# A fifth resident buffer for the gate weights, made from dead regions of SBUF, with the pair-output tiles moved and the weight loads reordered

A Trainium2 kernel in raw Bass, reviewed for correctness before it was run.

## The reference

~~~python
import numpy as np
import jax
import jax.numpy as jnp
def _softmax(x, axis=-1):
    return jax.nn.softmax(x, axis=axis)
def _gelu(x):
    return jax.nn.gelu(x, approximate=True)
def _silu(x):
    return jax.nn.silu(x)
def _sigmoid(x):
    return jax.nn.sigmoid(x)
def _layernorm(x, axis=-1, eps=1e-05):
    m = jnp.mean(x, axis=axis, keepdims=True)
    v = jnp.var(x, axis=axis, keepdims=True)
    return (x - m) / jnp.sqrt(v + eps)
def _scatter_add(tgt, idx, src, axis=0):
    return tgt.at[idx].add(src)
def _segment_sum(src, seg, n):
    return jax.ops.segment_sum(src, seg, n)
kernel_name = 'mk_seq_preln_d1_jaxref_r4_f49497'
def setup_inputs(seed: int=0):
    np.random.seed(seed)
    _w = jnp.asarray
    def _L0_attn_setup():
        import jax, jax.numpy as jnp
        import numpy as np
        D_MODEL = 512
        GN_EPS = 1e-05
        key = jax.random.key(seed)
        ks = jax.random.split(key, 6)
        B, T, D = (4, 512, D_MODEL)
        s = 1.0 / np.sqrt(D)
        return {'x': jax.random.normal(ks[0], (B, T, D), dtype=jnp.float32), 'Wr': jax.random.normal(ks[1], (D, D), dtype=jnp.float32) * s, 'Wk': jax.random.normal(ks[2], (D, D), dtype=jnp.float32) * s, 'Wv': jax.random.normal(ks[3], (D, D), dtype=jnp.float32) * s, 'Wo': jax.random.normal(ks[4], (D, D), dtype=jnp.float32) * s, 'decay': jnp.ones((D,), dtype=jnp.float32) * 0.99, 'gn_weight': jnp.ones((D,), dtype=jnp.float32), 'gn_bias': jnp.zeros((D,), dtype=jnp.float32)}
    _L0_attn_in = _L0_attn_setup()
    def _L0_ffn_setup():
        import jax, jax.numpy as jnp
        import numpy as np
        E = 64
        K = 4
        H = 512
        I = 384
        C = 64
        B, S = (1, 512)
        key = jax.random.key(seed)
        ks = jax.random.split(key, 8)
        sh = 1.0 / np.sqrt(H).astype(np.float32)
        si = 1.0 / np.sqrt(I).astype(np.float32)
        return {'x': jax.random.normal(ks[0], (B, S, H), jnp.float32), 'w_router': jax.random.normal(ks[1], (E, H), jnp.float32) * sh, 'w_gate': jax.random.normal(ks[2], (E, H, I), jnp.float32) * sh, 'w_up': jax.random.normal(ks[3], (E, H, I), jnp.float32) * sh, 'w_down': jax.random.normal(ks[4], (E, I, H), jnp.float32) * si, 'w_sh_gate': jax.random.normal(ks[5], (H, I), jnp.float32) * sh, 'w_sh_up': jax.random.normal(ks[6], (H, I), jnp.float32) * sh, 'w_sh_down': jax.random.normal(ks[7], (I, H), jnp.float32) * si}
    _L0_ffn_in = _L0_ffn_setup()
    _d = {'L0_attn_x': _L0_attn_in['x'], 'L0_attn_Wr': _L0_attn_in['Wr'], 'L0_attn_Wk': _L0_attn_in['Wk'], 'L0_attn_Wv': _L0_attn_in['Wv'], 'L0_attn_Wo': _L0_attn_in['Wo'], 'L0_attn_decay': _L0_attn_in['decay'], 'L0_attn_gn_weight': _L0_attn_in['gn_weight'], 'L0_attn_gn_bias': _L0_attn_in['gn_bias'], 'L0_ffn_w_router': _L0_ffn_in['w_router'], 'L0_ffn_w_gate': _L0_ffn_in['w_gate'], 'L0_ffn_w_up': _L0_ffn_in['w_up'], 'L0_ffn_w_down': _L0_ffn_in['w_down'], 'L0_ffn_w_sh_gate': _L0_ffn_in['w_sh_gate'], 'L0_ffn_w_sh_up': _L0_ffn_in['w_sh_up'], 'L0_ffn_w_sh_down': _L0_ffn_in['w_sh_down']}
    _x0 = _d['L0_attn_x']
    _d['L0_attn_x'] = jax.random.normal(jax.random.fold_in(jax.random.key(seed), 1), (2, 1024, 512), dtype=_x0.dtype)
    del _x0
    return _d
def reference(L0_attn_x, L0_attn_Wr, L0_attn_Wk, L0_attn_Wv, L0_attn_Wo, L0_attn_decay, L0_attn_gn_weight, L0_attn_gn_bias, L0_ffn_w_router, L0_ffn_w_gate, L0_ffn_w_up, L0_ffn_w_down, L0_ffn_w_sh_gate, L0_ffn_w_sh_up, L0_ffn_w_sh_down):
    def _L0_attn_ref(x, Wr, Wk, Wv, Wo, decay, gn_weight, gn_bias):
        import jax, jax.numpy as jnp
        import numpy as np
        D_MODEL = 512
        GN_EPS = 1e-05
        B, T, D = x.shape
        r = jax.nn.sigmoid(jnp.einsum('btd,ed->bte', x, Wr))
        k = jnp.einsum('btd,ed->bte', x, Wk)
        v = jnp.einsum('btd,ed->bte', x, Wv)
        d = jax.nn.sigmoid(decay)
        log_decay = jnp.log(jnp.clip(d, 1e-07, None))
        pos = jnp.arange(T, dtype=x.dtype)
        scale = jnp.exp(pos[:, None] * log_decay[None, :])
        scaled = k * v / jnp.clip(scale, 1e-10, None)[None]
        state = jnp.cumsum(scaled, axis=1) * scale[None]
        out = r * state
        mean = jnp.mean(out, axis=(1, 2), keepdims=True)
        var = jnp.mean(jnp.square(out - mean), axis=(1, 2), keepdims=True)
        normed = (out - mean) * jax.lax.rsqrt(var + GN_EPS)
        normed = normed * gn_weight + gn_bias
        return jnp.einsum('btd,ed->bte', normed, Wo)
    def _L0_ffn_ref(x, w_router, w_gate, w_up, w_down, w_sh_gate, w_sh_up, w_sh_down):
        import jax, jax.numpy as jnp
        import numpy as np
        E = 64
        K = 4
        H = 512
        I = 384
        C = 64
        B, S = (1, 512)
        b, s, h = x.shape
        xf = x.reshape(-1, h)
        T = xf.shape[0]
        P = T * K
        logits = xf @ w_router.T
        top_vals, top_idx = jax.lax.top_k(logits, K)
        w_tok = jax.nn.softmax(top_vals.astype(jnp.float32), axis=-1)
        e_flat = top_idx.reshape(-1)
        tok_flat = jnp.repeat(jnp.arange(T), K)
        w_flat = w_tok.reshape(-1)
        order = jnp.argsort(e_flat)
        tok_s = tok_flat[order]
        w_s = w_flat[order]
        counts = jnp.zeros((E,), jnp.int32).at[e_flat].add(1)
        offsets = jnp.cumsum(counts) - counts
        pos = offsets[:, None] + jnp.arange(C)[None, :]
        valid = jnp.arange(C)[None, :] < counts[:, None]
        pos_c = jnp.clip(pos, 0, P - 1)
        tok_ec = tok_s[pos_c]
        w_ec = jnp.where(valid, w_s[pos_c], 0.0)
        x_ec = xf[tok_ec]
        g = jax.nn.silu(jnp.einsum('ech,ehi->eci', x_ec, w_gate))
        u = jnp.einsum('ech,ehi->eci', x_ec, w_up)
        y = jnp.einsum('eci,eih->ech', g * u, w_down)
        contrib = (y * w_ec[..., None]).reshape(-1, h)
        combined = jnp.zeros_like(xf).at[tok_ec.reshape(-1)].add(contrib)
        sg = jax.nn.silu(xf @ w_sh_gate)
        su = xf @ w_sh_up
        combined = combined + sg * su @ w_sh_down
        return combined.reshape(b, s, h)
    x = L0_attn_x
    x = x + _L0_attn_ref(_layernorm(x, axis=-1), L0_attn_Wr, L0_attn_Wk, L0_attn_Wv, L0_attn_Wo, L0_attn_decay, L0_attn_gn_weight, L0_attn_gn_bias)
    x = x + _L0_ffn_ref(_layernorm(x, axis=-1), L0_ffn_w_router, L0_ffn_w_gate, L0_ffn_w_up, L0_ffn_w_down, L0_ffn_w_sh_gate, L0_ffn_w_sh_up, L0_ffn_w_sh_down)
    return x
_drawn_inputs = setup_inputs
def setup_inputs(seed=0):
    import zlib
    import numpy as np
    out = dict(_drawn_inputs(seed))
    spreads = {'L0_attn_decay': (0.9900000095367432, 0.2),
     'L0_attn_gn_weight': (1.0, 0.2),
     'L0_attn_gn_bias': (0.0, 0.1)}
    factors = {}
    for name, (base, spread) in spreads.items():
        noise = np.random.default_rng([zlib.crc32(name.encode()), seed]).standard_normal(out[name].shape)
        drawn = base * np.exp(spread * noise) if base else spread * noise
        out[name] = jnp.asarray(drawn.astype(out[name].dtype))
    for name, factor in factors.items():
        out[name] = (out[name] * factor).astype(out[name].dtype)
    return out
~~~

## The kernel before

This version passed the check below.

Parts that the change does not touch are left out, as marked.

~~~python
from contextlib import ExitStack
import concourse.bass as bass
from concourse import mybir
F32 = mybir.dt.float32
F32R = mybir.dt.float32r
U32 = mybir.dt.uint32
I32 = mybir.dt.int32
BF16 = mybir.dt.bfloat16
ALU = mybir.AluOpType
ACT = mybir.ActivationFunctionType
AX = mybir.AxisListType
P = 128
SEQS, T, D = 2, 1024, 512
TOKENS = SEQS * T
KC = D // P
TILES = T // P
HALF = 512
STEPS = KC * T // HALF
E, TOPK, I, C = 64, 4, 384, 64
IC = I // P
ROW = D + E
LN_EPS = 1e-5
SENTINEL, TAKEN = -3.0e38, -3.3e38
NORMS = 2 * TILES + 1
MEMBER = 4096.0
GROUPS = E // 4
W = KC * I
SLOTS = 3
PIECES = 2
FILL = 2 * PIECES * 16
ADD = 16
LEAD = 4
TAIL = 3
SHARED = TOKENS // P - LEAD
LATE = TOKENS // P - LEAD
FIRST = 3
def moe_block(nc, x, wr, wk, wv, wo, decay, gn_w, gn_b, w_router, w_gate, w_up, w_down,
              sh_gate, sh_up, sh_down, out):
    xw_dram = nc.dram_tensor("xw_dram", [TOKENS, ROW], F32, kind="Internal").ap()
    xt_dram = nc.dram_tensor("xt_dram", [TOKENS // P, P, D], F32, kind="Internal").ap()
    with ExitStack() as ctx:
        def sem(name):
            return ctx.enter_context(nc.semaphore(name))
        def sem2(name):
            return [sem(f"{name}{u}") for u in range(2)]
        bank = [ctx.enter_context(nc.psum_tensor(f"bank{i}", [P, 512], F32)) for i in range(8)]
        ps_r, ps_k, ps_v, ps_t = bank[0:2], bank[2:4], bank[4:6], bank[6:8]
# ... lines 48 to 50 left out
        start = (nc.sbuf_base + 63) // 64 * 64
        top = [start]
        def room(size):
            at = top[0]
            top[0] += size
            return at
        def tile(name, shape, dt=F32, at=None):
            size = 4
            for n in shape[1:]:
                size *= n
            return nc.alloc_sbuf_tensor_at(name, shape, dt, offset=room((size + 31) // 32 * 32) if at is None else at)
        K4 = 4 * T
        ident = tile("ident", [P, P])
# ... lines 64 to 68 left out
        gnw_sb, gnb_sb = tile("gnw_sb", [P, KC]), tile("gnb_sb", [P, KC])
        ramp_at = room(HALF * 4)
        ramp = tile("ramp", [P, HALF], at=ramp_at)
        router_sb = tile("router_sb", [P, KC, E])
        wo_at = room(2 * KC * D * 4)
        wo_hi, wo_lo = (tile(f"wo_{n}", [P, KC, D], F32R, at=wo_at + i * KC * D * 4) for i, n in enumerate(("hi", "lo")))
        row_w, row_b = tile("row_w", [P, D]), tile("row_b", [P, D])
        w_at = [room(2 * 3 * W * 4) for _ in range(2)]
        assert 3 * 2 * KC * P == 2 * W
        w_parts = tile("w_parts", [P, KC, 3, 2, KC, P], F32R, at=w_at[0])
        w_hi, w_lo = ([w_parts[:, :, i, side, :, :] for i in range(3)] for side in range(2))
        ring_at = w_at[0] + 16 * K4
        RING = 4
        ring = [tile(f"ring{i}", [P, D], at=ring_at + i * 2048) for i in range(RING)]
        assert ring_at + RING * 2048 <= top[0]
        xhi_at = room(4 * K4)
        x_at = (xhi_at, w_at[0] + 12 * K4)
        x_hi, x_lo = ([tile(f"x_{part}{h}", [P, KC, HALF], F32R, at=x_at[h] + side * 2 * K4) for h in range(2)]
                      for side, part in enumerate(("hi", "lo")))
        scale_at, inv_at, out_at = room(4 * K4), room(4 * K4), room(8 * K4)
        scale, inv = tile("scale", [P, KC, T], at=scale_at), tile("inv", [P, KC, T], at=inv_at)
        out_hi, out_lo = (tile(f"out_{n}", [P, KC, T], F32R, at=out_at + i * 4 * K4) for i, n in enumerate(("hi", "lo")))
        raw = [tile(f"{n}_raw", [P, KC, D], at=out_at + i * 2 * K4) for i, n in enumerate(("wr", "wv", "wk", "wo"))]
        rx_at, vx_at, st_at = room(K4), room(K4), room(K4)
        r_sb = [tile(f"r_sb{u}", [P, HALF], at=rx_at + u * 2048) for u in range(2)]
# ... lines 94 to 97 left out
        pos_i = tile("pos_i", [P, T], I32, at=st_at)
        xin_at, xn_at, xw_at = room(K4), room(K4), room(K4)
        xin = [tile(f"xin{u}", [P, D], at=a) for u, a in enumerate((xin_at, xin_at + 2048, st_at + 2048))]
        xn = [tile(f"xn{u}", [P, D], at=xn_at + u * 2048) for u in range(2)]
        kv = tile("kv", [P, HALF], at=xw_at)
        x2_second = tile("x2_second", [P, TILES, D], at=inv_at)
        x2 = [ring[n % RING] for n in range(TILES)] + [x2_second[:, n, :] for n in range(TILES)]
        xw_spots = [xw_at, xw_at + 2048, vx_at, vx_at + 2048]
        xw_ring = [tile(f"xw_ring{i}", [P, D], at=a) for i, a in enumerate(xw_spots)]
        xw = [xw_ring[n % 4] for n in range(TILES)] + [tile(f"xw{n}", [P, D], at=(xin_at if n < 2 else scale_at) + n * 2048) for n in range(TILES)]
        xwT_ring = [tile(f"xwT{i}", [P, KC, P], at=a) for i, a in enumerate((rx_at, rx_at + 2048, vx_at, vx_at + 2048))]
        xwT_late = [tile(f"xwT_late{i}", [P, KC, P], at=(wo_at + 4 * ROW * 4, wo_at + 2 * ROW * 4, wo_at + 2 * ROW * 4 + 2048, st_at)[i]) for i in range(4)]
        xwT = [xwT_ring[n % 2] for n in range(TILES)] + xwT_ring + xwT_late
        stats = tile("stats", [P, 6])
        mv = [tile(f"mv{u}", [P, 2]) for u in range(4)]
        var_eps = [tile(f"var_eps{u}", [P, 1]) for u in range(4)]
        rstd = [tile(f"rstd{u}", [P, 1]) for u in range(4)]
        neg_mean = [tile(f"neg_mean{u}", [P, 1]) for u in range(4)]
        shift = [tile(f"shift{u}", [P, 1]) for u in range(4)]
        gstats = tile("gstats", [P, STEPS, 6])
        gmv = tile("gmv", [P, 2])
        gtmp = tile("gtmp", [P, 4])
        grstd, grow = tile("grstd", [P, 1]), tile("grow", [P, 1])
        logits_at = room(TILES * (E + 4) * 4)
        logits = tile("logits", [P, TILES, E + 4], at=logits_at)
        top8 = tile("top8", [P, TILES, 8])
        pick8 = tile("pick8", [P, TILES, 8])
        mask = tile("mask", [P, TILES, E], BF16, at=xn_at)
        wgt = tile("wgt", [P, TILES, E], at=xn_at + 2048)
        wsum = tile("wsum", [P, TILES, 1])
        key = tile("key", [P, HALF + C])
        best = tile("best", [P, C])
        cand = tile("cand", [E, 2 * C], at=xin_at + 1024)
        slots = tile("slots", [E, C], at=xin_at + 512)
        bump = tile("bump", [E, C], at=xin_at + 768)
        tok2 = tile("tok2", [E, 2, C], at=xin_at)
        pair_idx = tile("pair_idx", [P, E // 2], U32)
        pair_tok = tile("pair_tok", [P, E // 2])
        midx = [[tile(f"midx{r}{u}", [P, 1], U32) for u in range(2)] for r in range(3)]
        tok_col = [tile(f"tok_col{u}", [P, 1]) for u in range(2)]
        twice = tile("twice", [P, 1])
        wcol = [[tile(f"wcol{r}{u}", [P, 1]) for u in range(2)] for r in range(3)]
        arena_end = top[0]
        top[0] = xhi_at
        sh_sb = tile("sh_sb", [P, 3, W])
        xT = tile("xT", [P, KC, P], at=xn_at + 2048)
        xS = [tile(f"xS{r}", [P, KC, P], at=wo_at + 4 * ROW * 4 + W * 4 + r * 2048) for r in range(2)]
        assert 4 * ROW * 4 + W * 4 + 2 * 2048 <= 2 * KC * D * 4 + 2 * D * 4
        sg, gu = ([tile(f"{name}{n}", [P, I], at=None if n < 1 else xw_at + i * I * 4) for n in range(2)]
                  for i, name in enumerate(("sg", "gu")))
        guT = [tile(f"guT{n}", [P, IC, P], at=None if n < 1 else st_at + 2048) for n in range(2)]
        y, y_low = tile("y", [P, D], F32R, at=ramp_at), tile("y_low", [P, D], F32R, at=logits_at)
        ym = [tile(f"ym{u}", [P, D]) for u in range(2)]
        same_at = [room(P * 4) for _ in range(2)]
        same = [tile(f"same{u}", [P, P], F32R, at=a) for u, a in enumerate(same_at)]
        same_whole = [tile(f"same_whole{u}", [P, P], at=a) for u, a in enumerate(same_at)]
        y_whole = tile("y_whole", [P, D], at=ramp_at)
        shared_tok = tile("shared_tok", [P, C])
        yS = tile("yS", [P, 3, D], at=vx_at)
        assert st_at == vx_at + K4
        extra_at = inv_at + (LATE - TILES) * 2048 - 2 * W * 4
        assert top[0] <= extra_at
        extra = [[tile(f"extra{k}{e}", [P, W], at=a) for e, a in enumerate(places)]
                 for k, places in enumerate(((extra_at, extra_at + W * 4), (xin_at, wo_at + 4 * ROW * 4)))]
        assert W * 4 <= 3 * 2048
        w_at.append(out_at)
        assert out_at + 2 * 3 * W * 4 <= vx_at
        w_sb = [tile(f"w_sb{n}", [P, 3, 2, W], at=a) for n, a in enumerate(w_at)]
        xg = [[tile(f"xg{r}{u}", [P, ROW], at=wo_at + (2 * r + u) * ROW * 4) for u in range(2)] for r in range(2)]
        ctx.enter_context(nc.sbuf_tensor("arena", [P, (arena_end - nc.sbuf_base + 3) // 4], F32))
        def place(p, k):
            return p % (SLOTS + 1 if k < 2 else SLOTS)
        def uses(p, k):
            return p // (SLOTS + 1 if k < 2 else SLOTS)
        def matrix(p, e, k):
            return extra[k][e][:, :] if place(p, k) == SLOTS else w_sb[place(p, k)][:, k, e, :]
        def pair_bank(j, u):
            return ps_d[j == GROUPS - 1 and u == 1]
        def has_shared(j):
            return j == 0 or FIRST <= j < FIRST + SHARED
        def item(j):
            return LEAD + j - FIRST if j else TAIL
        def in_parts(j, u):
            return has_shared(j + u)
        def gate_up(p, e, k):
            return matrix(p, e, k).rearrange("p (c n) -> p c n", c=KC)
        def down(p, e):
            return matrix(p, e, 2).rearrange("p (c n) -> p c n", c=IC)
        sh_gu = [sh_sb[:, w, :].rearrange("p (c n) -> p c n", c=KC) for w in range(2)]
        sh_dn = sh_sb[:, 2, :].rearrange("p (c n) -> p c n", c=IC)
        def fill_matrix(eng, p, k, experts=range(2)):
            for e in experts:
                src = (w_gate, w_up, w_down)[k][p * 2 + e].rearrange("(p c) n -> p (c n)", p=P)
                for h in range(PIECES):
                    cols = slice(h * W // PIECES, (h + 1) * W // PIECES)
                    eng.dma_start(matrix(p, e, k)[:, cols], src[:, cols]).then_inc(w_full[k][place(p, k)], 16)
        def chunk(ap, c, n=KC):
            return ap.rearrange("p (m c) -> p c m", c=n)[:, c, :]
        BATCHES = range(FIRST + 2, FIRST + SHARED, 3)
        def landed(j, u):
            return (2 * j + 1 + u + sum(b < j + u for b in BATCHES)) * ADD
        def turned_stores(i):
            return 16 * len(range(i, LATE, 4))
        def need(eng, s, v):
            if v > 0:
                eng.wait_ge(s, v)
        dec_in, vectors_in = sem("dec_in"), sem("vectors_in")
        raw_in = [sem(f"raw_in{i}") for i in range(4)]
        router_in = sem("router_in")
        sh_full = sem("sh_full")
        ident_steps = sem("ident_steps")
        const_ready = sem("const_ready")
        setup = sem("setup")
        power_ready, inv_made = sem("power_ready"), sem("inv_made")
# ... lines 212 to 229 left out
        gmean_ready = sem("gmean_ready")
        stat_done = sem("stat_done")
        outhi_done, outlo_done = sem("outhi_done"), sem("outlo_done")
        row_ready = sem("row_ready")
        xrow_done = sem("xrow_done")
        y_ready = sem("y_ready")
        x2_done, xw_ready = sem("x2_done"), sem("xw_ready")
        xw_turned, xwT_ready = sem("xw_turned"), sem("xwT_ready")
        logit_ready, logit_copied = sem("logit_ready"), sem("logit_copied")
        x2_stored, xw_stored, xwT_stored = ([sem(f"{n}{i}") for i in range(4)] for n in ("x2_stored", "xw_stored", "xwT_stored"))
        mask_ready, diff_ready, wgt_ready = sem("mask_ready"), sem("diff_ready"), sem("wgt_ready")
        exp_done = sem("exp_done")
        wgt_stored = sem("wgt_stored")
        late_stored = sem("late_stored")
        masked, sums_ready = sem("masked"), sem("sums_ready")
        mask_turned, keys_made = sem("mask_turned"), sem("keys_made")
        best_ready, best_moved = sem("best_ready"), sem("best_moved")
        tok_ready, tok_turned, idx_ready = sem("tok_ready"), sem("tok_turned"), sem("idx_ready")
        w_full = [[sem(f"w_full{k}_{i}") for i in range(SLOTS + (k < 2))] for k in range(3)]
        xg_full = [sem2(f"xg_full{r}") for r in range(2)]
        xg_turned, xT_ready, wcol_ready = sem2("xg_turned"), sem2("xT_ready"), sem2("wcol_ready")
        xS_full = [sem(f"xS_full{r}") for r in range(2)]
        g_ready, u_ready, sg_ready, gu_ready, gu_turned, guT_ready, d_ready = (
            [sem(f"{n}{u}") for u in range(3)]
            for n in ("g_ready", "u_ready", "sg_ready", "gu_ready", "gu_turned", "guT_ready", "d_ready"))
        y_out, ylow_ready, ym_ready, yS_ready = sem2("y_out"), sem2("ylow_ready"), sem2("ym_ready"), sem("yS_ready")
        tok_col_ready, tok_row_ready = sem2("tok_col_ready"), sem2("tok_row_ready")
        same_ready, midx_ready, m_ready = sem2("same_ready"), sem2("midx_ready"), sem2("m_ready")
        pair_tok_ready = sem("pair_tok_ready")
        added = sem("added")
        def xin_place(n):
            if n < TILES and n not in (4, 5):
                i = n % 6
                return ring[i], ring_full[i], 16 * (n // 6 + 1)
            if n < TILES:
                return xin[n % 2], xin_full[n % 2], 16
            i, u = divmod(n - TILES, 3)
            return xin[u], xin_full[u], 16 * (i + 1 + (u < 2))
        def xc_place(n):
            i = n % RING if n < TILES else (n - TILES) // 2
            before = 2 if i < 2 else 1
            return x2[n], ring_full[i], 16 * (before + (n // RING if n < TILES else TILES // RING) + 1)
        def tile_part(x, n):
            h, i = divmod(n % TILES, TILES // 2)
            return x[h][:, :, i * P:(i + 1) * P]
        def split(ap, k):
            return ap[:, k, :].rearrange("p (c m) -> p c m", m=P)
        def turned_after(s):
            return {0: (4,), 1: (5, 6), 2: (7,)}.get(s, ())
        class Steps:
            def __init__(self, eng, s):
                self.eng, self.s, self.base, self.n = eng, s, 0, 0
            def then(self, ins, apart=False):
                self.n += 1
                ins.then_inc(self.s, 1)
                self.eng.wait_ge(self.s, self.base + self.n)
                if apart:
                    self.eng.nop(nofuse=True)
        block = ctx.enter_context(nc.Block())
        @block.sync
        def _(sp):
            def load_x(n, place):
                dst, full, _ = place(n)
                sp.dma_start(dst[:, :], x[n * P:(n + 1) * P, :]).then_inc(full, 16)
            def load_matrix(p, k):
                if k < 2 and p > SLOTS:
                    sp.wait_ge((g_ready, u_ready)[k][p % 2], p // 2 - 1)
                fill_matrix(sp, p, k)
            def load_down(p):
                sp.wait_ge(d_ready[(p - SLOTS) % 2], (p - SLOTS) // 2 + 1)
                fill_matrix(sp, p, 2)
            def load_shared_tile(t):
                if t >= 2:
                    sp.wait_ge(u_ready[2], t + LEAD - 1)
                sp.dma_start(xS[t % 2][:, :, :].rearrange("p c t -> p (c t)"),
                             xt_dram[t]).then_inc(xS_full[t % 2], 16)
            for n in range(2):
                load_x(n, xin_place)
            for n in range(2, 4):
                load_x(n, xin_place)
            for i, w in enumerate((wr, wv, wk)):
                sp.dma_start(raw[i][:, :, :], w.rearrange("(p c) n -> p c n", c=KC)).then_inc(raw_in[i], 16)
            sp.dma_start(gnw_sb[:, :], gn_w.rearrange("(c p) -> p c", p=P), allow_slow_non_contiguous=True).then_inc(vectors_in, 16)
            sp.dma_start(gnb_sb[:, :], gn_b.rearrange("(c p) -> p c", p=P), allow_slow_non_contiguous=True).then_inc(vectors_in, 16)
            sp.dma_start(raw[3][:, :, :], wo.rearrange("(c p) n -> p c n", p=P)).then_inc(raw_in[3], 16)
# ... lines 315 to 343 left out
            sp.wait_ge(k_ready, STEPS + KC)
            for k, w in enumerate((sh_gate, sh_up, sh_down)):
                sp.dma_start(sh_sb[:, k, :], w.rearrange("(p c) n -> p (c n)", p=P)).then_inc(sh_full, 16)
            for c in range(KC):
                load_second_rows(c)
                sp.wait_ge(k_ready, STEPS + KC + c + 1)
                load_matrix(c // 3, c % 3)
            load_matrix(1, 1)
            fill_matrix(sp, 1, 2, (0,))
            sp.wait_ge(y_ready, 2 * TILES)
            for k in range(2):
                load_matrix(2, k)
            sp.wait_ge(row_ready, SEQS)
            for t in range(2):
                sp.wait_ge(xwT_stored[t], 16)
                load_shared_tile(t)
            sp.wait_ge(logit_ready, 2 * TILES)
            for i in range(4):
                sp.wait_ge(xwT_stored[i], turned_stores(i))
            load_matrix(2, 2)
            for i in range(4):
                sp.wait_ge(x2_stored[i], turned_stores(i))
                sp.wait_ge(xw_stored[i], 16 * SEQS * TILES // 4)
            fill_matrix(sp, 3, 0)
            sp.wait_ge(u_ready[2], 1)
            fill_matrix(sp, 3, 1, (1,))
            sp.wait_ge(tok_turned, 1)
            fill_matrix(sp, 3, 1, (0,))
            for p in range(4, 2 * GROUPS):
                if p > 4:
                    load_down(p - 2)
                if p % 2 and 2 <= (p - 1) // 2 - FIRST < SHARED:
                    load_shared_tile((p - 1) // 2 - FIRST)
                for k in range(2):
                    load_matrix(p, k)
            load_down(2 * GROUPS - 2)
            load_down(2 * GROUPS - 1)
        @block.gpsimd
        def _(pool):
            seq = Steps(pool, pool_seq)
            pool.iota(pos_i[:, :], pattern=[[1, T]], base=0, channel_multiplier=0).then_inc(const_ready, 1)
            pool.memset(minus_half[:, :], -0.5)
            pool.memset(ident[:, :], 0.0).then_inc(ident_steps, 1)
            pool.wait_ge(ident_steps, 1)
            pool.affine_select(out=ident[:, :], in_=ident[:, :], compare_op=ALU.not_equal, fill=1.0,
                               base=0, pattern=[[-1, P]], channel_multiplier=1).then_inc(ident_steps, 1)
            norms = [0]
            def powers(count):
                for _ in range(count):
# ... lines 393 to 408 left out
            def scale_step(s):
                u, b, c = s % 2, s // STEPS, s % KC
                h = s % STEPS // KC
                t = slice(h * HALF, (h + 1) * HALF)
                pool.wait_ge(vcopy_done, s + 1)
                if b == 0:
# ... lines 415 to 418 left out
            def out_low(s):
                u, c, h = s % 2, s % KC, s % STEPS // KC
                t = slice(h * HALF, (h + 1) * HALF)
                pool.wait_ge(outhi_done, s + 1)
                pool.tensor_tensor(out_lo[:, c, t], r_sb[u][:, :], out_hi[:, c, t].bitcast(F32),
# ... lines 424 to 446 left out
            def store_weights(b):
                pool.wait_ge(wgt_ready, b + 1)
                pool.dma_start(xw_dram[b * T:(b + 1) * T, D:ROW].rearrange("(i p) e -> p i e", p=P),
                               wgt[:, :, :]).then_inc(wgt_stored, 16)
            for s in range(STEPS):
                scale_step(s)
# ... lines 453 to 509 left out
            def add_group(j):
                add_pair(j, 0, landed(j - 1, 1) if j else 0)
                if j in BATCHES:
                    pool.wait_ge(yS_ready, j - FIRST + 1 + LEAD)
                    pool.wait_ge(added, landed(j, 0))
                    pool.nop(nofuse=True)
# ... lines 516 to 518 left out
            for i in range(4):
                pool.wait_ge(xw_stored[i], 16 * SEQS * TILES // 4)
            pool.wait_ge(wgt_stored, 16 * SEQS)
            pool.wait_ge(idx_ready, 2)
            for u in range(2):
                gather(0, u)
            pool.wait_ge(u_ready[2], TAIL)
            for u in range(2):
                gather(1, u)
            for i in range(4):
                pool.wait_ge(x2_stored[i], turned_stores(i))
            for j in range(GROUPS):
                if j + 2 < GROUPS:
                    for u in range(2):
                        gather(j + 2, u)
                if j == 0:
                    pool.wait_ge(late_stored, 16 * LEAD)
                add_group(j)
            pool.wait_ge(added, landed(GROUPS - 1, 1))
        @block.scalar
        def _(act):
# ... lines 540 to 586 left out
            def turned_xw(n):
                b = n // TILES
                act.wait_ge(xw_turned, n + 1)
                if n % TILES == 0:
                    act.wait_ge(outlo_done, (b + 1) * STEPS)
                last = n - 2
                if 0 <= last < TILES - 2:
                    act.wait_ge(logit_ready, last + 1)
                    act.wait_ge(xwT_stored[last % 4], 16 * (last // 4 + 1))
                if n == TILES + 4:
                    act.wait_ge(y_ready, 2 * TILES)
# ... lines 598 to 605 left out
            def store_late(t):
                act.wait_ge(yS_ready, t + 1)
                act.dma_start(out[(LATE + t) * P:(LATE + t + 1) * P, :], x2[LATE + t][:, :]).then_inc(late_stored, 16)
            def store_turned(n):
                act.wait_ge(xwT_ready, n + 1)
# ... lines 611 to 696 left out
            def turned_tokens(j, u):
                act.wait_ge(xg_turned[u], j + 1)
                need(act, u_ready[1 - u], j + u)
                act.activation(xT[:, :, :], ps_xt[:, :].rearrange("p (c t) -> p c t", c=KC),
                               ACT.Copy).then_inc(xT_ready[u], 1)
            def silu(j, u):
                act.wait_ge(g_ready[u], j + 1)
                need(act, gu_ready[1 - u], j + u)
                act.activation(sg[0][:, :], ps_g[0][:, 0:I], ACT.Silu).then_inc(sg_ready[u], 1)
            def silu_shared(t):
                act.wait_ge(g_ready[2], t + 1)
                need(act, gu_ready[2], t)
                act.activation(sg[1][:, :], ps_g[1][:, 0:I], ACT.Silu).then_inc(sg_ready[2], 1)
            def shared_out(t):
                act.wait_ge(d_ready[2], t + LEAD + 1)
                if t >= 3 and t % 3 == 0:
                    act.wait_ge(added, landed(t + FIRST - 1, 0) + ADD)
                act.activation(yS[:, t % 3, :], ps_d[1][:, :], ACT.Copy).then_inc(yS_ready, 1)
            def pair_out(j, u):
                act.wait_ge(d_ready[u], j + 1)
                need(act, m_ready[1 - u], j + u)
                act.wait_ge(wcol_ready[u], j + 1)
                y_to = (y if in_parts(j, u) else y_whole)[:, :]
                act.activation(y_to, pair_bank(j, u)[:, :], ACT.Copy, scale=wcol[j % 3][u][:, :]).then_inc(y_out[u], 1)
            def group(j):
                first, last, shared = j == 0, j == GROUPS - 1, has_shared(j)
                silu(j, 0)
                if not first:
# ... lines 725 to 731 left out
                pair_out(j, 0)
                if not last:
                    turned_tokens(j + 1, 0)
                else:
# ... lines 736 to 755 left out
            turned_tokens(0, 0)
            for j in range(GROUPS):
                group(j)
        @block.vector
        def _(dve):
# ... lines 761 to 765 left out
            def take_power():
                norms[1] += 1
                dve.wait_ge(rstd_ready, norms[1])
                return rstd[(norms[1] - 1) % 4]
            def row_stats(src, shifted=False):
                u = norms[0] % 4
                seq.then(dve.bn_stats(stats[:, :], src[:, :]))
                seq.then(dve.bn_aggr(mv[u][:, :], stats[:, :]))
                if shifted:
                    need(dve, shift_ready, norms[0] - TILES - 5)
                    seq.then(dve.tensor_scalar(neg_mean[u][:, :], mv[u][:, 0:1], -1.0, None, ALU.mult))
                give_variance(mv[u][:, 1:2])
            def normalise(src, dst):
                u = norms[1] % 4
                r = take_power()
                return dve.tensor_scalar(dst[:, :], src[:, :], mv[u][:, 0:1], r[:, :], ALU.subtract, ALU.mult)
            def x_stats(n):
                x_tile, full, value = xin_place(n)
# ... lines 784 to 985 left out
            def gated(j, u):
                dve.wait_ge(sg_ready[u], j + 1)
                dve.wait_ge(u_ready[u], j + 1)
                need(dve, gu_turned[1 - u], j + u)
                dve.tensor_tensor(gu[0][:, :], sg[0][:, :], ps_u[0][:, 0:I], ALU.mult).then_inc(gu_ready[u], 1)
# ... lines 991 to 994 left out
            def gated_shared(t):
                dve.wait_ge(sg_ready[2], t + 1)
                dve.wait_ge(u_ready[2], t + 1)
                need(dve, gu_turned[2], t)
                dve.tensor_tensor(gu[1][:, :], sg[1][:, :], ps_u[1][:, 0:I], ALU.mult).then_inc(gu_ready[2], 1)
# ... lines 1000 to 1015 left out
            gated_shared(1)
            dve.wait_ge(xw_stored[0], 16 * SEQS * TILES // 4)
            dve.wait_ge(best_moved, 2)
            seq.then(dve.tensor_tensor(slots[:, :], best[0:E, :], ps_u[0][0:E, C - 1::-1], ALU.max))
# ... lines 1020 to 1050 left out
            def low_part(j, u):
                dve.wait_ge(y_out[u], j + 1)
                need(dve, m_ready[1 - u], j + u)
                dve.wait_ge(wcol_ready[u], j + 1)
                dve.scalar_tensor_tensor(out=y_low[:, :], in0=pair_bank(j, u)[:, :], scalar=wcol[j % 3][u][:, :],
                                         in1=y[:, :].bitcast(F32), op0=ALU.mult, op1=ALU.subtract).then_inc(ylow_ready[u], 1)
            def columns(j, u):
# ... lines 1058 to 1063 left out
            def group(j):
                first, last, shared = j == 0, j == GROUPS - 1, has_shared(j)
                columns(j, 0)
                gated(j, 0)
                turn_copy(j, 0)
                if shared and not first:
                    low_part(j - 1, 1)
                columns(j, 1)
# ... lines 1072 to 1088 left out
                same_tokens(j, 1)
            for j in range(GROUPS):
                group(j)
            merged_out(GROUPS - 1, 1)
        @block.tensor
        def _(pe):
# ... lines 1095 to 1109 left out
            def step(s):
# ... lines 1111 to 1114 left out
                if s % STEPS in (0, KC):
                    pe.wait_ge(xlo_ready, s // STEPS * TILES + (h + 1) * TILES // 2)
                for i, (ps, free, ready) in enumerate(((ps_r, sig_done, r_ready), (ps_v, vcopy_done, v_ready),
                                                       (ps_k, kv_done, k_ready))):
                    if s == 0:
                        pe.wait_ge(hi_ready, i + 1)
                    need(pe, free, s - 1)
                    if s == 1 and i:
                        pe.wait_ge(rows_copied, i)
                    parts = []
# ... lines 1125 to 1127 left out
                    if s == 0:
                        parts = parts[0::3] + parts[1::3] + parts[2::3]
                    for n, (w, xp) in enumerate(parts):
                        if s == 0 and n == 2 * KC:
                            pe.wait_ge((lo_ready, v_lo_ready, lo_ready)[i], (1, 1, 2)[i])
                        ins = pe.matmul(ps[u][:, :], w, xp, start=(n == 0), stop=(n == len(parts) - 1))
# ... lines 1134 to 1138 left out
            def project(n):
# ... lines 1140 to 1147 left out
                for c in range(KC):
                    hi, lo = out_hi[:, c, i * P:(i + 1) * P], out_lo[:, c, i * P:(i + 1) * P]
                    parts += [(hi, wo_hi[:, c, :]), (hi, wo_lo[:, c, :]), (lo, wo_hi[:, c, :])]
                for m, (o, w) in enumerate(parts):
                    ins = pe.matmul(ps_y[n % 4][:, :], o, w, start=(m == 0), stop=(m == len(parts) - 1))
                ins.then_inc(y_ready, 1)
            def turn_xw(n):
# ... lines 1155 to 1157 left out
                if n == 0:
                    pe.wait_ge(xlo_ready, TILES - 1)
                elif b and n < TILES + 2:
                    pe.wait_ge(keys_made, 1)
                else:
# ... lines 1163 to 1234 left out
            def late_product(t, w, chunks=range(KC)):
                ps, ready = ((ps_g[1], g_ready[2]), (ps_u[1], u_ready[2]))[w]
                need(pe, (sg_ready, gu_ready)[w][2], t)
                for c in chunks:
# ... lines 1239 to 1242 left out
            def shared_product(t, w):
                pe.wait_ge(xS_full[t % 2], 16 * (t // 2 + 1))
                ps, ready = ((ps_g[1], g_ready[2]), (ps_u[1], u_ready[2]))[w]
                pe.wait_ge((sg_ready, gu_ready)[w][2], t + LEAD)
                for c in range(KC):
                    ins = pe.matmul(ps[:, 0:I], xS[t % 2][:, c, :], sh_gu[w][:, c, :],
# ... lines 1249 to 1297 left out
            def merge_pair(j, u):
                pe.wait_ge(same_ready[u], j + 1)
                if in_parts(j, u):
                    pe.wait_ge(ylow_ready[u], sum(in_parts(i, u) for i in range(j + 1)))
                    pe.matmul(pair_bank(j, u)[:, :], same[u][:, :], y[:, :], start=True, stop=False)
                    pe.matmul(pair_bank(j, u)[:, :], same[u][:, :], y_low[:, :], start=False, stop=True).then_inc(m_ready[u], 1)
                else:
                    pe.wait_ge(y_out[u], j + 1)
                    pe.matmul(pair_bank(j, u)[:, :], same_whole[u][:, :], y_whole[:, :],
                              start=True, stop=True).then_inc(m_ready[u], 1)
            def weights_in(p, k):
                pe.wait_ge(w_full[k][place(p, k)], FILL * (uses(p, k) + 1))
            def gate_and_up(j, u):
                pe.wait_ge(xT_ready[u], j + 1)
                for k, (ps, ready) in enumerate(((ps_g[0], g_ready[u]), (ps_u[0], u_ready[u]))):
                    weights_in(2 * j + u, k)
                    need(pe, (sg_ready, gu_ready)[k][1 - u], j + u)
                    for c in range(KC):
                        for e in range(2):
                            ins = pe.matmul(ps[e * C:(e + 1) * C, 0:I], xT[:, c, e * C:(e + 1) * C],
                                            gate_up(2 * j + u, e, k)[:, c, :], start=(c == 0), stop=(c == KC - 1))
                    ins.then_inc(ready, 1)
            def turn_gated(j, u):
                pe.wait_ge(gu_ready[u], j + 1)
                need(pe, same_ready[1 - u], j + u)
                for c in range(IC):
                    ins = pe.transpose(ps_ht[:, c * P:(c + 1) * P], chunk(gu[0][:, :], c, IC), ident[:, :])
                ins.then_inc(gu_turned[u], 1)
            def down_pair(j, u):
                pe.wait_ge(guT_ready[u], j + 1)
                weights_in(2 * j + u, 2)
                if j == GROUPS - 1 and u == 1:
                    pe.wait_ge(yS_ready, TOKENS // P)
                else:
                    need(pe, ym_ready[1 - u], j + u)
                for c in range(IC):
                    for e in range(2):
                        ins = pe.matmul(pair_bank(j, u)[e * C:(e + 1) * C, :], guT[0][:, c, e * C:(e + 1) * C],
                                        down(2 * j + u, e)[:, c, :], start=(c == 0), stop=(c == IC - 1))
                ins.then_inc(d_ready[u], 1)
            def group(j):
                first, last, shared = j == 0, j == GROUPS - 1, has_shared(j)
                gate_and_up(j, 0)
                if not first:
# ... lines 1342 to 1358 left out
                turn_gated(j, 1)
                if not last:
                    turn_tokens(j + 1, 0)
                if shared:
                    down_shared(item(j))
                merge_pair(j, 0)
                turn_tokens_of_pair(j, 1)
                if last:
                    down_pair(j, 1)
                    merge_pair(j, 1)
            pe.wait_ge(guT_ready[2], TAIL)
            turn_tokens(0, 0)
            for j in range(GROUPS):
                group(j)
_ARGS = ["L0_attn_x", "L0_attn_Wr", "L0_attn_Wk", "L0_attn_Wv", "L0_attn_Wo", "L0_attn_decay", "L0_attn_gn_weight",
         "L0_attn_gn_bias", "L0_ffn_w_router", "L0_ffn_w_gate", "L0_ffn_w_up", "L0_ffn_w_down",
         "L0_ffn_w_sh_gate", "L0_ffn_w_sh_up", "L0_ffn_w_sh_down"]
_SWAPPED = {"L0_attn_Wr", "L0_attn_Wk", "L0_attn_Wv", "L0_attn_Wo", "L0_ffn_w_router"}
def kernel(**inputs):
# ... lines 1378 to 1383 left out
    for name in _ARGS:
# ... lines 1385 to 1391 left out
        args.append(nc.dram_tensor(f"in_{name}", a.shape, _mybir.dt.from_np(a.dtype), kind="ExternalInput").ap())
    shape = inputs["L0_attn_x"].shape
    out = nc.dram_tensor("out_dram", (shape[0] * shape[1], shape[2]), F32, kind="ExternalOutput").ap()
    moe_block(nc, *args, out)
    r = _run(nc, [arrays], core_ids=[0])
    return r.results[0]["out_dram"].reshape(shape)
~~~

## The change

The gate matrices get five places in rotation instead of four, so that pair 4's gate weights can start loading before pair 0 is finished. The fifth place is four half-matrix pieces laid over memory that is dead by then: the ramp and router weights, the top-8/key/best scratch, and three late rows of `x2_second`. To free the ramp, `y`, `y_whole` and `y_low` move onto the old statistics and logits area. The sync queue fills pair 4 piece by piece, each piece after the semaphore that shows its region is free.

~~~diff
--- before.py
+++ after.py
@@ -119,15 +119,17 @@
         gtmp = tile("gtmp", [P, 4])
         grstd, grow = tile("grstd", [P, 1]), tile("grow", [P, 1])
         logits_at = room(TILES * (E + 4) * 4)
         logits = tile("logits", [P, TILES, E + 4], at=logits_at)
+        top8_at = top[0]
         top8 = tile("top8", [P, TILES, 8])
         pick8 = tile("pick8", [P, TILES, 8])
         mask = tile("mask", [P, TILES, E], BF16, at=xn_at)
         wgt = tile("wgt", [P, TILES, E], at=xn_at + 2048)
         wsum = tile("wsum", [P, TILES, 1])
         key = tile("key", [P, HALF + C])
         best = tile("best", [P, C])
+        best_end = top[0]
         cand = tile("cand", [E, 2 * C], at=xin_at + 1024)
         slots = tile("slots", [E, C], at=xin_at + 512)
         bump = tile("bump", [E, C], at=xin_at + 768)
         tok2 = tile("tok2", [E, 2, C], at=xin_at)
@@ -145,14 +147,18 @@
         assert 4 * ROW * 4 + W * 4 + 2 * 2048 <= 2 * KC * D * 4 + 2 * D * 4
         sg, gu = ([tile(f"{name}{n}", [P, I], at=None if n < 1 else xw_at + i * I * 4) for n in range(2)]
                   for i, name in enumerate(("sg", "gu")))
         guT = [tile(f"guT{n}", [P, IC, P], at=None if n < 1 else st_at + 2048) for n in range(2)]
-        y, y_low = tile("y", [P, D], F32R, at=ramp_at), tile("y_low", [P, D], F32R, at=logits_at)
+        y_at = xw_at + 2 * I * 4
+        assert y_at + 2 * 2048 <= top8_at and top8_at + W * 2 <= best_end
+        y_whole = tile("y_whole", [P, D], at=y_at)
+        y, y_low = tile("y", [P, D], F32R, at=y_at), tile("y_low", [P, D], F32R, at=y_at + 2048)
+        spare = [[tile(f"spare{e}{h}", [P, W // PIECES], at=a) for h, a in enumerate(places)]
+                 for e, places in enumerate(((ramp_at, top8_at), (inv_at + 8192, inv_at + 8192 + W * 2)))]
         ym = [tile(f"ym{u}", [P, D]) for u in range(2)]
         same_at = [room(P * 4) for _ in range(2)]
         same = [tile(f"same{u}", [P, P], F32R, at=a) for u, a in enumerate(same_at)]
         same_whole = [tile(f"same_whole{u}", [P, P], at=a) for u, a in enumerate(same_at)]
-        y_whole = tile("y_whole", [P, D], at=ramp_at)
         shared_tok = tile("shared_tok", [P, C])
         yS = tile("yS", [P, 3, D], at=vx_at)
         assert st_at == vx_at + K4
         extra_at = inv_at + (LATE - TILES) * 2048 - 2 * W * 4
@@ -165,11 +171,11 @@
         w_sb = [tile(f"w_sb{n}", [P, 3, 2, W], at=a) for n, a in enumerate(w_at)]
         xg = [[tile(f"xg{r}{u}", [P, ROW], at=wo_at + (2 * r + u) * ROW * 4) for u in range(2)] for r in range(2)]
         ctx.enter_context(nc.sbuf_tensor("arena", [P, (arena_end - nc.sbuf_base + 3) // 4], F32))
         def place(p, k):
-            return p % (SLOTS + 1 if k < 2 else SLOTS)
+            return p % (SLOTS + 2 - k)
         def uses(p, k):
-            return p // (SLOTS + 1 if k < 2 else SLOTS)
+            return p // (SLOTS + 2 - k)
         def matrix(p, e, k):
             return extra[k][e][:, :] if place(p, k) == SLOTS else w_sb[place(p, k)][:, k, e, :]
         def pair_bank(j, u):
             return ps_d[j == GROUPS - 1 and u == 1]
@@ -178,20 +184,25 @@
         def item(j):
             return LEAD + j - FIRST if j else TAIL
         def in_parts(j, u):
             return has_shared(j + u)
-        def gate_up(p, e, k):
-            return matrix(p, e, k).rearrange("p (c n) -> p c n", c=KC)
+        def piece(p, e, k, h):
+            if k == 0 and place(p, k) == SLOTS + 1:
+                return spare[e][h][:, :]
+            return matrix(p, e, k)[:, h * W // PIECES:(h + 1) * W // PIECES]
+        def gate_up(p, e, k, c):
+            return piece(p, e, k, c * PIECES // KC).rearrange("p (c n) -> p c n", n=I)[:, c % (KC // PIECES), :]
         def down(p, e):
             return matrix(p, e, 2).rearrange("p (c n) -> p c n", c=IC)
         sh_gu = [sh_sb[:, w, :].rearrange("p (c n) -> p c n", c=KC) for w in range(2)]
         sh_dn = sh_sb[:, 2, :].rearrange("p (c n) -> p c n", c=IC)
+        def fill_piece(eng, p, e, k, h):
+            src = (w_gate, w_up, w_down)[k][p * 2 + e].rearrange("(p c) n -> p (c n)", p=P)
+            eng.dma_start(piece(p, e, k, h), src[:, h * W // PIECES:(h + 1) * W // PIECES]).then_inc(w_full[k][place(p, k)], 16)
         def fill_matrix(eng, p, k, experts=range(2)):
             for e in experts:
-                src = (w_gate, w_up, w_down)[k][p * 2 + e].rearrange("(p c) n -> p (c n)", p=P)
                 for h in range(PIECES):
-                    cols = slice(h * W // PIECES, (h + 1) * W // PIECES)
-                    eng.dma_start(matrix(p, e, k)[:, cols], src[:, cols]).then_inc(w_full[k][place(p, k)], 16)
+                    fill_piece(eng, p, e, k, h)
         def chunk(ap, c, n=KC):
             return ap.rearrange("p (m c) -> p c m", c=n)[:, c, :]
         BATCHES = range(FIRST + 2, FIRST + SHARED, 3)
         def landed(j, u):
@@ -244,9 +255,9 @@
         masked, sums_ready = sem("masked"), sem("sums_ready")
         mask_turned, keys_made = sem("mask_turned"), sem("keys_made")
         best_ready, best_moved = sem("best_ready"), sem("best_moved")
         tok_ready, tok_turned, idx_ready = sem("tok_ready"), sem("tok_turned"), sem("idx_ready")
-        w_full = [[sem(f"w_full{k}_{i}") for i in range(SLOTS + (k < 2))] for k in range(3)]
+        w_full = [[sem(f"w_full{k}_{i}") for i in range(SLOTS + 2 - k)] for k in range(3)]
         xg_full = [sem2(f"xg_full{r}") for r in range(2)]
         xg_turned, xT_ready, wcol_ready = sem2("xg_turned"), sem2("xT_ready"), sem2("wcol_ready")
         xS_full = [sem(f"xS_full{r}") for r in range(2)]
         g_ready, u_ready, sg_ready, gu_ready, gu_turned, guT_ready, d_ready = (
@@ -291,10 +302,11 @@
             def load_x(n, place):
                 dst, full, _ = place(n)
                 sp.dma_start(dst[:, :], x[n * P:(n + 1) * P, :]).then_inc(full, 16)
             def load_matrix(p, k):
-                if k < 2 and p > SLOTS:
-                    sp.wait_ge((g_ready, u_ready)[k][p % 2], p // 2 - 1)
+                last = p - (SLOTS + 2 - k)
+                if k < 2 and last >= 0:
+                    sp.wait_ge((g_ready, u_ready)[k][last % 2], last // 2 + 1)
                 fill_matrix(sp, p, k)
             def load_down(p):
                 sp.wait_ge(d_ready[(p - SLOTS) % 2], (p - SLOTS) // 2 + 1)
                 fill_matrix(sp, p, 2)
@@ -368,11 +380,17 @@
             sp.wait_ge(u_ready[2], 1)
             fill_matrix(sp, 3, 1, (1,))
             sp.wait_ge(tok_turned, 1)
             fill_matrix(sp, 3, 1, (0,))
-            for p in range(4, 2 * GROUPS):
-                if p > 4:
-                    load_down(p - 2)
+            fill_piece(sp, 4, 0, 0, 0)
+            sp.wait_ge(wgt_stored, 16 * SEQS)
+            fill_piece(sp, 4, 0, 0, 1)
+            load_matrix(4, 1)
+            sp.wait_ge(late_stored, 16 * LEAD)
+            for h in range(PIECES):
+                fill_piece(sp, 4, 1, 0, h)
+            for p in range(5, 2 * GROUPS):
+                load_down(p - 2)
                 if p % 2 and 2 <= (p - 1) // 2 - FIRST < SHARED:
                     load_shared_tile((p - 1) // 2 - FIRST)
                 for k in range(2):
                     load_matrix(p, k)
@@ -1314,9 +1332,9 @@
                     need(pe, (sg_ready, gu_ready)[k][1 - u], j + u)
                     for c in range(KC):
                         for e in range(2):
                             ins = pe.matmul(ps[e * C:(e + 1) * C, 0:I], xT[:, c, e * C:(e + 1) * C],
-                                            gate_up(2 * j + u, e, k)[:, c, :], start=(c == 0), stop=(c == KC - 1))
+                                            gate_up(2 * j + u, e, k, c), start=(c == 0), stop=(c == KC - 1))
                     ins.then_inc(ready, 1)
             def turn_gated(j, u):
                 pe.wait_ge(gu_ready[u], j + 1)
                 need(pe, same_ready[1 - u], j + u)
~~~

## The check

The check is the build for the chip, then a run in the instruction-level simulator with its race detector on. The run must end, and the outputs must be finite and agree with the reference within bounds. The ways it can end:

A. it passes
B. a data race: two accesses to the same memory (SBUF, PSUM or DRAM) that nothing orders, a PSUM bank conflict among them
C. a semaphore race: a wait that different increments can meet, or an increment or clear that is not ordered with a wait and can change what the wait sees
D. deadlock or hang: instructions wait on each other for ever, whether the build finds the cycle, the simulator stops, or the run times out
E. NaN or inf turns up in an output or on the way
F. wrong values: finite, but they differ from the reference by more than the check allows
G. a read of memory that was never written or still holds another tile's data, or an access out of bounds
H. the build refuses the kernel: no space, an operand or instruction that the hardware rules do not allow, or a check of the builder such as low-precision accumulation
I. the chip stops the program with an error

## The review, before the run

**Geometry.** A piece is `W // PIECES` = 768 floats = 3072 bytes.
- `ramp_at` holds `ramp` (2048) and then `router_sb` (1024), so `spare[0][0]` ends exactly at `wo_at`, where `xg` begins.
- From `top8_at`: 256 + 256 + 32 + 2304 + 256 = 3104 bytes up to `best_end`, so 3072 fits.
- `extra_at` is `inv_at - 4096`, so `extra[0][1]` ends at `inv_at + 8192`, where `spare[1]` starts. Its 6144 bytes cover `x2[12..14]` and stop 2048 short of `out_at`, where `w_sb[2]` begins.
- `y_at` is `xw_at + 3072`, just after `gu1`. The small tiles after `xw_at + 4096` take 992 bytes, so logits span `xw_at + 5088` to `xw_at + 7264` and `top8_at` is `xw_at + 7264`. `y_low` ends at `xw_at + 7168`. Both parts of the new assert hold.

**Indices.** `gate_up` takes piece `c * PIECES // KC` = 0,0,1,1 and row `c % 2` = 0,1,0,1, the same order as the old `(c n)` view. Place 4 exists only for k=0, and `piece` catches it before `matrix` could index `w_sb[4]`.

**Semaphore counts.** `w_full[0]` has five entries. Pair 4 sends two pieces for expert 0 and two for expert 1, 4 × 16 = 64 = `FILL`. `place` and `uses` share the divisor 5/4/3, and the PE's `weights_in` uses both. A refill waits `last // 2 + 1` on `[last % 2]`, with `last` = p-5 for gate and p-4 for up. For p=9 that is `g_ready[0] >= 3`, pair 4's gate product. The PE had waited for all 64 by then, so two fills of one place never share a count in flight. p ≤ 4 (gate) and p ≤ 3 (up) take no wait, and these are first uses.

**First fill of each spare.**
- Ramp/router: the sync queue has already passed `logit_ready, 2 * TILES` (last router read) and `tok_turned, 1`. The token transpose follows key, best and slots, so the ramp's expected last use is behind it.
- top8/key/best: `tok_turned` covers key and best. `wgt_stored, 16 * SEQS` covers top8, pick8 and wsum through `wgt_ready`; it is the full count of both stores.
- `x2[12..14]`: `late_stored, 16 * LEAD` = 64, the full count of the four `store_late` transfers. Each of those follows `yS_ready`. Tiles below 12 use the other stores.

**Moved y.** The first write is `pair_out(0, 0)` on ScalarE. `turned_tokens(0, 0)` precedes it there, behind `xg_turned`, the gather, and Pool's waits on every `xw_stored` and on `wgt_stored`. The tail of `xw_ring[1]`, the statistics and the logits are upstream of that chain. y, y_low and PE ordering (`m_ready`, `ylow_ready`) is unchanged, and y and y_whole already shared an address.

**Deadlock.** The new wait is `sp.wait_ge(late_stored, 16 * LEAD)`, ahead of `load_down(3)` and pair 4's expert 1. Groups 0 and 1 need gate/up of pairs 0–3 and down of pairs 0–2, all issued earlier. In the PE's group, `down_pair(j, 1)` of a non-last group runs in the next one, so down 3 is first needed in group 2. Late tile 3 is `item(0)`, done in group 0, and Pool already waits for `late_stored` before `add_group(0)`. The wait on `wgt_stored` precedes any gather, so it adds no cycle. Down loads still run from p-2 = 3 to 29, then 30 and 31.

**Rest.** No extra room is taken, one semaphore is added, and dtypes and arithmetic are the same.

**Least trusted.** The last readers of ramp and key are in omitted lines. If one of them runs after `tok_turned`, the early fills race with it. Next is the omitted position of `store_late(TAIL)`: in ScalarE's group 2, after `silu(2, 0)`, it would deadlock, but at the end of group 0 or anywhere in group 1 it is safe. The first is not likely, because `tok_turned` already gated the reuse of `slots`, `cand` and `tok2`.

Chances: A 0.83, B 0.08, C 0.01, D 0.03, E 0.01, F 0.02, G 0.01, H 0.01, I 0.00.

Forecast: A

## The result

The version passed the check. It also gave the right result on a Trainium2 chip.

## An earlier try

An earlier version of this change failed with a semaphore race:

~~~text
SemaphoreRace: Activation (I-1948) increments semaphore 177:late_stored from 32 to 48 and is not ordered after SP (I-351)'s wait for it >= 32, which can be met by Activation (I-1927) (incremented it to 16), Activation (I-1932) (incremented it to 32) and also by Activation (I-1932) (incremented it to 32) and this update: on hardware the wait may pass after either.
~~~

From that version to this one:

~~~diff
--- before.py
+++ after.py
@@ -378,23 +378,22 @@
                 sp.wait_ge(xw_stored[i], 16 * SEQS * TILES // 4)
             fill_matrix(sp, 3, 0)
             sp.wait_ge(u_ready[2], 1)
             fill_matrix(sp, 3, 1, (1,))
             sp.wait_ge(tok_turned, 1)
             fill_matrix(sp, 3, 1, (0,))
             fill_piece(sp, 4, 0, 0, 0)
             sp.wait_ge(wgt_stored, 16 * SEQS)
             fill_piece(sp, 4, 0, 0, 1)
-            sp.wait_ge(late_stored, 16 * 2)
-            fill_piece(sp, 4, 1, 0, 0)
             load_matrix(4, 1)
-            sp.wait_ge(late_stored, 16 * 3)
-            fill_piece(sp, 4, 1, 0, 1)
+            sp.wait_ge(late_stored, 16 * LEAD)
+            for h in range(PIECES):
+                fill_piece(sp, 4, 1, 0, h)
             for p in range(5, 2 * GROUPS):
                 load_down(p - 2)
                 if p % 2 and 2 <= (p - 1) // 2 - FIRST < SHARED:
                     load_shared_tile((p - 1) // 2 - FIRST)
                 for k in range(2):
                     load_matrix(p, k)
             load_down(2 * GROUPS - 2)
             load_down(2 * GROUPS - 1)
         @block.gpsimd
~~~

## Which parts matter

Each of these was run through the same check:

- the change without its part at lines 248 to 296 (from `w_full = [[sem(f"w_full{k}_{i}") for i in range(SLOTS + (k < 2))] for `) of the kernel before: was refused by the build ("IndexError: list index out of range /   line 1412, in kernel: moe_block(nc, *args, out) /   line 300, in moe_block: @block.sync")

## Why

The earlier try settles the riskiest place. There, sync waited `sp.wait_ge(late_stored, 16 * 2)` before `fill_piece(sp, 4, 1, 0, 0)`, and `16 * 3` before the second half.

The byte counts behind those numbers were right. `x2_second` rows are 2048 bytes and the spare pieces 3072, so the first piece covers `x2[12]` and half of `x2[13]`, and the second covers the rest of `x2[13]` and all of `x2[14]`. Two and three stores free them.

But `store_late` adds 16 per transfer to one semaphore, and nothing held the third store back until sync had passed its wait. The tool reported that the update "from 32 to 48 and is not ordered after SP (I-351)'s wait for it >= 32". A count of 32 does not say which two stores have finished. The Trainium skill, "DMA: Bandwidth & Descriptors", explains the hardware side: a transfer runs on up to 16 engines that finish independently, so a later transfer's early completions can fill an earlier one's count.

This version waits once, `sp.wait_ge(late_stored, 16 * LEAD)`, that is 64. Four stores of 16 make exactly 64, so only all of them together can meet it. The price is also waiting for `x2[15]`, which no spare piece touches. The tool named only the wait for 32; the wait for 48 has the same form but was not reported separately.

The other new wait on a DMA count follows the same rule. `wgt_stored, 16 * SEQS` is the full count of both weight stores. The ramp and router piece goes out after `logit_ready, 2 * TILES` and `tok_turned, 1`, which sync has already passed.

The five places need five gate semaphores. `place(4, 0)` is 4, and the old list for k=0 had four entries. The run without lines 248 to 296 was refused with "IndexError: list index out of range". That part also holds the `load_matrix` wait, so the run says nothing about the wait itself.

By the code, the old wait would be safe, though it names a later pair than the place needs. For gate loads it names pair p-4, while the place now belongs to pair p-5 (not run). A half-made edit would name the wrong pair. With the new count but `[p % 2]`, p=6 would wait for `g_ready[0] >= 1`, pair 0's product, while place 6 % 5 = 1 last held pair 1. In this queue `load_down(4)` comes just before and waits for `d_ready[1] >= 1`, pair 1's down product, which follows pair 1's gate product, so the order would still hold, but through that other wait and not through the one written for it (not run). `last % 2` with `last // 2 + 1` names the right pair.

The counts on `w_full` stay sound. Each fill is four pieces of 16, or `FILL` = 64. The next fill of that place waits for a gate product that the tensor engine issued only after seeing all 64.

The layout holds by sums. Ramp 2048 plus router 1024 is exactly 3072, ending at `wo_at`. From `top8_at` to `best_end` is 3104 against 3072. `y_at` follows `gu1`, and `y_low` ends before `top8_at`; the assert guards the `top8_at` sum and the end of `y_low`, and nothing in the printed code asserts the ramp and router sum.

The new wait on `late_stored` hangs nothing. In sync's queue the gate and up fills of pairs 0 to 3 and pair 2's down fill come before it, and pair 3's down fill comes after it. The gpsimd queue already waited for the same value before `add_group(0)`.

The evidence does not settle which omitted lines order the last readers of `ramp`, `key` and `best`, or where `store_late` is called. The pass shows only that the order they give is sufficient.

## On a chip

The version also gave the right result on a Trainium2 chip, so the pass was borne out there; nothing shown repeats that run or times it, so the gain from the fifth place is open. One point where a chip could differ is DMA completion order, which the Trainium skill, "DMA: Bandwidth & Descriptors", says is not first-in first-out, and this version's new DMA waits use only full counts.

## The review in hindsight

The forecast was right. The step that decided it was checking each new DMA wait against the total number of increments: "`late_stored, 16 * LEAD` = 64, the full count of the four `store_late` transfers", and likewise "the full count of both stores" for `wgt_stored`. That is the very property the earlier try lacked.

The review stated the full count without saying why a smaller one would fail, although it used the same idea for the gate fills: "so two fills of one place never share a count in flight".

It recomputed the parity of the refill wait with `last`, and checked p=9 by numbers. It also summed the ramp and router bytes, which no printed assert covers. The two doubts it kept, the omitted last readers of the scratch and the position of `store_late(TAIL)`, rest on lines left out above, and the pass closed both. No real flaw was found in it.

## What to carry to other kernels

When a buffer is laid over memory that several transfers still read, and these share one semaphore, wait for the full count of all transfers that may be in flight. A wait for "the first two" can be met by increments of the third, as the earlier try showed.
When a rotation gains a place, change the modulus, the semaphore list and the refill wait together; with the list and the refill wait left as they were, the build stopped on an index error. Recompute the parity of the wait from the pair that last held the place, not from the pair being loaded.
